# A change to a kernel

A Trainium2 kernel in Tile for eight cores. Each change is traced through the code before it is run; then its result is given, and at the end why.

## The inputs

From the reference program:

~~~python
kernel_name = 'mk_vit_tower_d1_tok_img2048_r4_af148f'
~~~

The reference program's inputs, by name, type and shape, before any split over the cores:

~~~text
x: bfloat16 [8, 256, 64, 2]
L0_tok_log_dt: bfloat16 [256]
L0_tok_log_w_real: bfloat16 [256, 64]
L0_tok_w_imag: bfloat16 [256, 64]
L0_attn_w_q: bfloat16 [512, 2048]
L0_attn_w_k: bfloat16 [512, 512]
L0_attn_w_v: bfloat16 [512, 512]
L0_attn_w_o: bfloat16 [2048, 512]
L0_ffn_select_weight: bfloat16 [8, 512, 8]
L0_ffn_select_mean_diff: bfloat16 [8, 512]
L0_ffn_imp_center: bfloat16 [8]
L0_ffn_imp_slope: bfloat16 [8]
L0_ffn_lora_update: bfloat16 [8, 512, 8]
L0_ffn_lora_degen: bfloat16 [8, 512, 8]
L0_ffn_bias_w: bfloat16 [8, 512]
L0_ffn_debias_w: bfloat16 [8, 512]
~~~

## The kernel

This version passes the check below.

~~~python
import numpy as np
import ml_dtypes
import concourse.bass as bass
import concourse.tile as tile
from concourse import mybir
from concourse.libnrt import PhysicalAddress, get_dma_mask_from_physical, logical_to_physical_core_id
BF = mybir.dt.bfloat16
F32 = mybir.dt.float32
ACT = mybir.ActivationFunctionType
ALU = mybir.AluOpType
AX = mybir.AxisListType
ET = mybir.EngineType
MAGIC = 12582912.0
TWO_PI = 6.283185
def input_shard_spec():
    ax = ("core_a", "core_b", "hbm")
    return {
        "x": (None, ax, None, None),
        "L0_tok_log_dt": (ax,),
        "L0_tok_log_w_real": (ax, None),
        "L0_tok_w_imag": (ax, None),
    }
def bc(ap, axis, n):
    ap = ap.unsqueeze(axis)
    shape = list(ap.shape)
    shape[axis] = n
    return ap.broadcast_to(shape)
def host_consts():
    p = np.arange(128)
    ident = np.eye(128, dtype=np.float32)
    mask = np.where(p[None, :] > p[:, None], np.float32(-1e30), np.float32(0.0))
    mask = np.concatenate([np.zeros((128, 128), np.float32), mask], axis=1)
    ones = np.ones((128, 128), np.float32)
    d = p % 64
    inv = 1.0 / 10000.0 ** (np.arange(0, 128, 2, dtype=np.float64) / 128)
    ang = np.arange(256)[None, :] * inv[d][:, None]
    cos, sin = np.cos(ang), np.sin(ang)
    sgn = np.where(p < 64, 1.0, -1.0)[:, None]
    sc = 1.0 / np.sqrt(128.0)
    sin_s = sin * sgn
    blob = np.concatenate([ident, ones, mask, cos * sc, sin_s * sc, cos, sin], axis=1)
    r = p % 2
    ph = np.zeros((128, 6), np.float64)
    ph[:, 0] = np.where(r == 0, 0.25, 0.0)
    ph[:, 1] = np.where(r == 0, 0.5, 0.25)
    ph[:, 2] = 0.25
    ph[:, 3] = 0.0
    ph[:, 4] = np.where(r == 0, 0.25, 0.5)
    ph[:, 5] = np.where(r == 0, 0.5, -0.25)
    lvec = np.concatenate([np.arange(16) * 8.0, np.arange(8), np.arange(4) * 128.0])
    f = np.zeros((128, 64), np.float64)
    f[:, 0:28] = lvec[None, :]
    f[:, 28:34] = ph
    f[:, 34:40] = ph * TWO_PI
    f[:, 40] = 1e-5
    f[:, 41] = np.float64(TWO_PI) * 0.25
    f[:, 42:50] = 2.0 ** (100 - 28 * np.arange(8))[None, :]
    perm = np.zeros((128, 128), np.float32)
    perm[p ^ 1, p] = np.where(r == 0, -1.0, 1.0)
    blob = np.concatenate([ident, perm, blob[:, 128:]], axis=1)
    return blob.astype(ml_dtypes.bfloat16), f.astype(np.float32)
def kernel(tc, ins, outs):
    nc = tc.nc
    out = outs[0]
    V, S, G, T, SY = nc.vector, nc.scalar, nc.gpsimd, nc.tensor, nc.sync
    x, log_dt, lwr, wim = ins["x"], ins["L0_tok_log_dt"], ins["L0_tok_log_w_real"], ins["L0_tok_w_imag"]
    wq, wk, wv, wo = (ins["L0_attn_w_" + c] for c in "qkvo")
    fsel, fmean, fcen, fslo, fupd, fdeg, fbias, fdeb = (
        ins["L0_ffn_" + n] for n in ("select_weight", "select_mean_diff", "imp_center", "imp_slope",
                                     "lora_update", "lora_degen", "bias_w", "debias_w"))
    cb_np, cf_np = host_consts()
    cb_d = nc.inline_tensor(cb_np)
    cf_d = nc.inline_tensor(cf_np)
    groups = [list(range(8))]
    with (
        tc.sbuf_pool(name="w", bufs=1) as wp,
        tc.sbuf_pool(name="wk", bufs=2) as kp,
        tc.sbuf_pool(name="xs", bufs=8) as xp_,
        tc.sbuf_pool(name="pk", bufs=3) as pk,
        tc.sbuf_pool(name="nsp", bufs=3) as nsp,
        tc.psum_pool(name="sc", bufs=4) as psc,
        tc.psum_pool(name="pt", bufs=1) as ppt,
        tc.psum_pool(name="po", bufs=1) as ppo,
        tc.psum_pool(name="acc", bufs=2) as pac,
    ):
        S.preload_act_table_set("natural_log_exp_and_others")
        ldt = wp.tile([32, 1], BF, name="ldt")
        wrw = wp.tile([32, 64], BF, name="wrw")
        wiw = wp.tile([32, 64], BF, name="wiw")
        xt = wp.tile([128, 2, 128], BF, name="xt")
        cf = wp.tile([128, 64], F32, name="cf")
        cb0 = wp.tile([128, 384], BF, name="cb0")
        cb = wp.tile([128, 1280], BF, name="cb")
        SY.dma_start(out=ldt[:], in_=log_dt[:].unsqueeze(1))
        SY.dma_start(out=wrw[:], in_=lwr[:, :])
        SY.dma_start(out=wiw[:], in_=wim[:, :])
        SY.dma_start(out=cf[:], in_=cf_d[:, :])
        SY.dma_start(out=xt[:], in_=x[:, :, :, :].flatten().rearrange("(t p f) -> p t f", t=2, p=128))
        SY.dma_start(out=cb0[:], in_=cb_d[:, 0:384])
        ident, perm, ones = (cb0[:, 128 * i:128 * i + 128] for i in range(3))
        maskb = cb[:, 0:256]
        cosk, sink, cosq, sinq = (cb[:, 256 + 256 * i:512 + 256 * i] for i in range(4))
        eps = cf[:, 40:41]
        wk_s = wp.tile([128, 4, 512], BF, name="wk_s")
        wv_s = wp.tile([128, 4, 512], BF, name="wv_s")
        wq_s = wp.tile([128, 4, 2048], BF, name="wq_s")
        wo_s = wp.tile([128, 16, 512], BF, name="wo_s")
        SY.dma_start(out=wk_s[:], in_=wk.rearrange("(b p) d -> p b d", p=128))
        SY.dma_start(out=cb[:], in_=cb_d[:, 384:1664])
        SY.dma_start(out=wv_s[:], in_=wv.rearrange("(b p) d -> p b d", p=128))
        for i in range(4):
            SY.dma_start(out=wq_s[:, i, :], in_=wq[128 * i:128 * i + 128, :])
        wf = wp.tile([128, 4, 144], BF, name="wf")
        dg = wp.tile([128, 4, 8, 9], BF, name="dg")
        md = wp.tile([24, 512], BF, name="md")
        rhs72 = wp.tile([72, 512], BF, name="rhs72")
        cs = wp.tile([1, 16], BF, name="cs")
        G.memset(wf[:, :, 72:144], 0.0)
        wfs = wf[:, :, 0:64].rearrange("p b (n s) -> p b n s", n=8)
        wfu = wf[:, :, 72:144].rearrange("p b (n s) -> p b n s", n=8)
        SY.dma_start(out=md[0:8, :], in_=fmean[:, :])
        SY.dma_start(out=md[8:16, :], in_=fdeb[:, :])
        SY.dma_start(out=md[16:24, :], in_=fbias[:, :])
        SY.dma_start(out=cs[:, 0:8], in_=fcen[:].unsqueeze(0))
        SY.dma_start(out=cs[:, 8:16], in_=fslo[:].unsqueeze(0))
        with nc.allow_non_contiguous_dma("ffn weights"):
            for b in range(4):
                sl = slice(128 * b, 128 * b + 128)
                SY.dma_start(out=wfs[:, b], in_=fsel[:, sl, :].rearrange("n p s -> p n s"))
                SY.dma_start(out=wfu[:, b, :, 0:8], in_=fupd[:, sl, :].rearrange("n p s -> p n s"))
        mt = wp.tile([128, 4, 24], BF, name="mt")
        pr = wp.tile([128, 4, 144], BF, name="pr")
        csb = wp.tile([128, 24], F32, name="csb")
        kc = wp.tile([128, 144], F32, name="kc")
        wm = wp.tile([128, 144], F32, name="wm")
        wc = wp.tile([128, 4, 144], BF, name="wc")
        order = tc.manual_schedule(engines={ET.PE, ET.DVE, ET.Activation, ET.Pool})
        order.__enter__()
        w1cm = tc.sbuf_pool(name="w1", bufs=1)
        w1 = w1cm.__enter__()
        identf = w1.tile([32, 32], F32, name="identf")
        G.memset(identf[:], 0.0)
        G.affine_select(out=identf[:], in_=identf[:], pattern=[[-1, 32]], compare_op=ALU.not_equal, fill=1.0,
                        base=0, channel_multiplier=1)
        dt_ = w1.tile([32, 1], F32, name="dt_")
        en = w1.tile([32, 64], F32, name="en")
        S.activation(out=dt_[:], in_=ldt[:], func=ACT.Exp)
        S.activation(out=en[:], in_=wrw[:], func=ACT.Exp)
        nat = w1.tile([32, 4, 64, 2], F32, name="nat")
        w2 = w1.tile([32, 64], F32, name="w2")
        w3 = w1.tile([32, 64], F32, name="w3")
        V.tensor_scalar(nat[:, 1], bc(en[:], 2, 2), dt_[:], -1.0, ALU.mult, ALU.mult)
        V.tensor_scalar(nat[:, 0], bc(wiw[:], 2, 2), dt_[:], 1.0 / (2.0 * np.pi), ALU.mult, ALU.mult)
        G.tensor_tensor(w2[:], en[:], en[:], ALU.mult)
        G.tensor_tensor(w3[:], wiw[:], wiw[:], ALU.mult)
        G.tensor_tensor(w2[:], w2[:], w3[:], ALU.add)
        tps = [(psc, "s")] * 4
        tq = w1.tile([128, 4, 32], F32, name="tq")
        def nat_t(i, eng):
            pool_, tag_ = tps[i]
            tp = pool_.tile([128, 32], F32, name=f"tp{i}", tag=tag_)
            T.transpose(tp[:], nat[:, i].rearrange("h n r -> h (n r)"), identf[:])
            if eng is S:
                S.copy(tq[:, i, :], tp[:])
            else:
                eng.tensor_copy(tq[:, i, :], tp[:])
        nat_t(1, V)
        nat_t(0, V)
        lvec = cf[:, 0:28]
        tt = w1.tile([128, 28, 32], F32, name="tt")
        ee = w1.tile([128, 28, 32], BF, name="ee")
        aa = w1.tile([128, 28, 32], F32, name="aa")
        er_t = w1.tile([128, 32], F32, name="er_t")
        er = er_t[:]
        kk = w1.tile([128, 2, 28, 32], F32, name="kk")
        dd = w1.tile([128, 2, 28, 32], F32, name="dd")
        ss = w1.tile([128, 2, 28, 32], BF, name="ss")
        tab = w1.tile([128, 2, 28, 32], BF, name="tab")
        rng = [(0, 16), (0, 16), (16, 24), (16, 24), (24, 28), (24, 28)]
        def scaled(dst, i, lo, hi, eng):
            eng.tensor_tensor(dst[:, lo:hi, :], bc(tq[:, i, :], 1, hi - lo), bc(lvec[:, lo:hi], 2, 32), ALU.mult)
        def trig(*gs):
            for g in gs:
                lo, hi = rng[g]
                V.tensor_scalar(kk[:, g % 2, lo:hi, :], tt[:, lo:hi, :], cf[:, 28 + g:29 + g], MAGIC, ALU.add, ALU.add)
            for g in gs:
                lo, hi = rng[g]
                V.scalar_tensor_tensor(dd[:, g % 2, lo:hi, :], kk[:, g % 2, lo:hi, :], MAGIC, tt[:, lo:hi, :],
                                       ALU.subtract, ALU.subtract)
        def sin(g):
            lo, hi = rng[g]
            return S.activation(out=ss[:, g % 2, lo:hi, :], in_=dd[:, g % 2, lo:hi, :], func=ACT.Sin,
                                scale=-TWO_PI, bias=cf[:, 34 + g:35 + g])
        scaled(tt, 0, 0, 16, V)
        scaled(aa, 1, 16, 28, G)
        scaled(aa, 1, 0, 16, V)
        scaled(tt, 0, 16, 28, G)
        S.activation(out=er, in_=tq[:, 1, :], func=ACT.Exp)
        S.activation(out=w3[:], in_=w2[:], func=ACT.Ln)
        S.activation(out=w2[:], in_=w3[:], func=ACT.Exp, scale=-1.0)
        S.activation(out=ee[:, 16:28, :], in_=aa[:, 16:28, :], func=ACT.Exp)
        S.activation(out=ee[:, 0:16, :], in_=aa[:, 0:16, :], func=ACT.Exp)
        G.tensor_tensor(nat[:, 2], bc(en[:], 2, 2), bc(w2[:], 2, 2), ALU.mult)
        G.tensor_tensor(nat[:, 3], bc(wiw[:], 2, 2), bc(w2[:], 2, 2), ALU.mult)
        trig(0)
        trig(2, 3)
        trig(4, 5)
        sin(0)
        sin(2)
        z1 = w1.tile([128, 6, 32], F32, name="z1")
        S.activation(out=z1[:, 0, :], in_=dd[:, 0, 17, :], func=ACT.Sin, scale=-TWO_PI, bias=cf[:, 36:37])
        sin(3)
        S.activation(out=z1[:, 1, :], in_=dd[:, 1, 17, :], func=ACT.Sin, scale=-TWO_PI)
        nat_t(2, S)
        nat_t(3, S)
        xps = [ppt.tile([128, 256], BF, name="xps0", tag="pt"), psc.tile([128, 256], BF, name="xps1", tag="s")]
        xdup = w1.tile([128, 2, 2, 64, 2], BF, name="xdup")
        xd = w1.tile([128, 2, 256], BF, name="xd")
        xv = xt[:].rearrange("p t (n r) -> p t n r", r=2)
        for comp in range(2):
            G.tensor_copy(xdup[:, comp], bc(xv[:, :, :, comp], 3, 2))
            for ti in range(2):
                T.transpose(xps[comp][:, 128 * ti:128 * ti + 128],
                            xdup[:, comp, ti].rearrange("p n r -> p (n r)"), ident)
        V.tensor_tensor(tab[:, 0, 0:16, :], ss[:, 0, 0:16, :], ee[:, 0:16, :], ALU.mult)
        xvp = ppo.tile([128, 16, 32], F32, name="xvp", tag="po")
        T.matmul(xvp[:], perm, tab[:, 0, 0:16, :], start=True, stop=True)
        V.tensor_tensor(tab[:, :, 16:24, :], ss[:, :, 16:24, :], bc(ee[:, 16:24, :], 1, 2), ALU.mult)
        sin(4)
        sin(5)
        S.copy(tab[:, 1, 0:16, :], xvp[:])
        for comp in range(2):
            S.copy(xd[:, comp, :], xps[comp][:])
        S.preload_act_table_set("natural_log_exp_and_others")
        NQ = 4
        HQ = 32 // NQ
        zab = [[w1.tile([128, 16, 8, HQ], BF, name=f"z{v}{hh}") for hh in range(NQ)] for v in range(2)]
        def zprod(v, hh):
            hs = slice(HQ * hh, HQ * hh + HQ)
            (G if (v, hh) in ((0, 3), (1, 3), (1, 2)) else V).tensor_tensor(zab[v][hh][:], bc(tab[:, v, 0:16, hs], 2, 8), bc(tab[:, v, 16:24, hs], 1, 16), ALU.mult)
        zprod(0, NQ - 1)
        zprod(1, NQ - 1)
        zprod(1, 2)
        V.tensor_tensor(z1[:, 3, :], z1[:, 0, :], er, ALU.mult)
        V.scalar_tensor_tensor(z1[:, 4, :], z1[:, 1, :], 2.0, er, ALU.mult, ALU.mult)
        V.tensor_scalar(z1[:, 3, :], z1[:, 3, :], -1.0, 2.0, ALU.add, ALU.mult)
        zprod(0, 0)
        fr = w1.tile([128, 4, 32], F32, name="fr")
        V.tensor_tensor(fr[:, 0:2, :], bc(z1[:, 3, :], 1, 2), tq[:, 2:4, :], ALU.mult)
        V.tensor_tensor(fr[:, 2:4, :], bc(z1[:, 4, :], 1, 2), tq[:, 2:4, :], ALU.mult)
        V.tensor_tensor(tab[:, :, 24:28, :], ss[:, :, 24:28, :], bc(ee[:, 24:28, :], 1, 2), ALU.mult)
        fq = w1.tile([128, 2, 32], BF, name="fq")
        V.tensor_tensor(fq[:, 0, :], fr[:, 3, :], fr[:, 0, :], ALU.subtract)
        V.scalar_tensor_tensor(fq[:, 1, :], fr[:, 2, :], -1.0, fr[:, 1, :], ALU.mult, ALU.subtract)
        zprod(1, 0)
        g1 = w1.tile([128, 2, 4, 32], BF, name="g1")
        g2 = w1.tile([128, 2, 4, 32], BF, name="g2")
        gg = w1.tile([128, 2, 4, 32], BF, name="gg")
        V.tensor_tensor(g1[:], tab[:, :, 24:28, :], bc(bc(fq[:, 0, :], 1, 4), 1, 2), ALU.mult)
        V.tensor_tensor(g2[:], tab[:, :, 24:28, :], bc(bc(fq[:, 1, :], 1, 4), 1, 2), ALU.mult)
        V.tensor_tensor(gg[:, 0], g1[:, 0], g2[:, 1], ALU.add)
        V.tensor_tensor(gg[:, 1], g1[:, 1], g2[:, 0], ALU.subtract)
        r1 = w1.tile([128, 8, 4, 32], BF, name="r1")
        r2 = w1.tile([128, 8, 4, 32], BF, name="r2")
        xdv = xd[:].rearrange("p k (c h) -> p k c h", c=8)
        send = wp.tile([128, 8, 4, 32], BF, name="send")
        wps = pac.tile([128, 384], F32, name="wps", tag="acc")
        def rprod(hs):
            V.tensor_tensor(r1[:, :, :, hs], bc(xdv[:, 0, :, hs], 2, 4), bc(gg[:, 0, :, hs], 1, 8), ALU.mult)
            V.tensor_tensor(r2[:, :, :, hs], bc(xdv[:, 1, :, hs], 2, 4), bc(gg[:, 1, :, hs], 1, 8), ALU.mult)
            V.tensor_tensor(r1[:, :, :, hs], r1[:, :, :, hs], r2[:, :, :, hs], ALU.add)
        rprod(slice(0, 16))
        zprod(0, 1)
        zprod(1, 1)
        rprod(slice(16, 32))
        zprod(0, 2)
        for hh in (0, 1, 3, 2):
            pool_, tag_ = tps[hh]
            ps = pool_.tile([128, HQ, 32], F32, name=f"s1_{hh}", tag=tag_)
            for h in range(HQ):
                rhs = r1[:, :, :, HQ * hh + h].rearrange("p c b -> p (c b)")
                for v in range(2):
                    T.matmul(ps[:, h, :], zab[v][hh][:, :, :, h].rearrange("p i j -> p (i j)"), rhs,
                             start=(v == 0), stop=(v == 1))
            if hh == 2:
                mps = ppt.tile([128, 4, 24], BF, name="mps", tag="pt")
                for b in range(4):
                    T.transpose(mps[:, b, :], md[:, 128 * b:128 * b + 128], ident[0:24, 0:24])
                V.tensor_scalar(mt[:], mps[:], -1.0, None, ALU.mult)
                for _ in range(5):
                    T.matmul(wps[:], ident, cb0[:], start=True, stop=True)
            S.copy(send[:, :, :, HQ * hh:HQ * hh + HQ], ps[:].rearrange("p h (c b) -> p c b h", c=8))
        order.__exit__(None, None, None)
        w1cm.__exit__(None, None, None)
        xr = wp.tile([128, 8, 128], BF, name="xr")
        with tc.collective(replica_groups=groups, shared_outs=[xr[:]], sems=1) as cc:
            (recv,) = cc.sems
            inc = cc.remote_dma_broadcast_einops(xr[:], send[:].rearrange("p c b h -> p c (b h)"),
                                                 remote_sem=recv, rearrange="R p S f -> S p R f")
            cc.wait_inc(recv, inc, acquire=[xr[:]])
        xrv = xr[:].rearrange("p r (b h) -> p r b h", b=4)
        xrb = xr[:].rearrange("p r (b h) -> p b r h", b=4)
        xm = wp.tile([128, 4, 256], BF, name="xm")
        sq = wp.tile([128, 4, 256], BF, name="sq")
        xc = wp.tile([128, 4, 256], BF, name="xc")
        s1 = psc.tile([128, 256], F32, name="ln_s1", tag="s")
        for b in range(4):
            T.matmul(s1[:], ones, xrv[:, :, b, :], start=(b == 0), stop=(b == 3))
        first = None
        for b in range(4):
            i_ = V.scalar_tensor_tensor(xm[:, b, :].rearrange("p (r h) -> p r h", r=8),
                                        s1[:].rearrange("p (r h) -> p r h", r=8), -1.0 / 512, xrb[:, b],
                                        ALU.mult, ALU.add)
            first = first or i_
            S.activation(out=sq[:, b, :], in_=xm[:, b, :], func=ACT.Square)
        G.tensor_copy(xc[:].rearrange("p b (r h) -> p b r h", r=8), xrb)
        def after_a2a(ins_):
            tc.add_manual_dep(ins_.ins, first.ins.name, mybir.DependencyInfo(
                mybir.DependencyClass.Sync, mybir.DependencyReason.DATA), reason="load behind the exchange")
        for i in range(4):
            after_a2a(SY.dma_start(out=wo_s[:, 4 * i:4 * i + 4, :],
                                   in_=wo[512 * i:512 * i + 512, :].rearrange("(b p) d -> p b d", p=128)))
            with nc.allow_non_contiguous_dma("ffn weights"):
                after_a2a(SY.dma_start(out=dg[:, i, :, 0:8],
                                       in_=fdeg[:, 128 * i:128 * i + 128, :].rearrange("n p s -> p n s")))
        prs = pr[:, :, 0:64].rearrange("p b (n s) -> p b n s", n=8)
        pru = pr[:, :, 72:144].rearrange("p b (n s) -> p b n s", n=8)
        G.tensor_scalar(wf[:, :, 64:72], mt[:, :, 0:8], 2.0, None, ALU.mult)
        for b in range(4):
            G.tensor_tensor(prs[:, b], wfs[:, b], bc(mt[:, b, 0:8], 2, 8), ALU.mult)
            G.tensor_tensor(pru[:, b], wfu[:, b], bc(mt[:, b, 8:16], 2, 9), ALU.mult)
        G.tensor_tensor(pr[:, :, 64:72], mt[:, :, 0:8], mt[:, :, 0:8], ALU.mult)
        lpcm = tc.sbuf_pool(name="late", bufs=1)
        lp = lpcm.__enter__()
        kT = lp.tile([128, 4, 256], BF, name="kT")
        kR = lp.tile([128, 4, 128], BF, name="kR")
        qA = [lp.tile([128, 2, 128], BF, name=f"qA{i}") for i in range(8)]
        qC = [lp.tile([128, 2, 128], BF, name=f"qC{i}") for i in range(8)]
        qB = [lp.tile([128, 2, 128], BF, name=f"qB{i}") for i in range(8)]
        v_s = [lp.tile([128, 512], BF, name=f"v{i}") for i in range(2)]
        def proj_mm(w, col0):
            ps = psc.tile([128, 2, 256], F32, name="pj", tag="s")
            for j in range(2):
                for b in range(4):
                    T.matmul(ps[:, j, :], w[:, b, col0 + 128 * j:col0 + 128 * j + 128], xm[:, b, :],
                             start=(b == 0), stop=(b == 3))
            xs = xp_.tile([128, 2, 256], BF, name="rp_x")
            S.copy(xs[:], ps[:])
            return xs
        order = tc.manual_schedule(engines={ET.PE, ET.DVE, ET.Activation, ET.Pool})
        order.__enter__()
        wps = psc.tile([128, 384], F32, name="wps2", tag="s")
        for _ in range(2):
            T.matmul(wps[:], ident, cb0[:], start=True, stop=True)
        kps0 = psc.tile([128, 2, 256], F32, name="pj", tag="s")
        s2 = psc.tile([128, 256], F32, name="ln_s2", tag="s")
        s2t = ppo.tile([128, 18], F32, name="ln_s2t", tag="po")
        T.matmul(s2t[:, 2:18], ones[0:1, :], cs[:], start=True, stop=True)
        for b in range(4):
            T.matmul(kps0[:, 0, :], wk_s[:, b, 0:128], xm[:, b, :], start=(b == 0), stop=(b == 3))
        for b in range(4):
            T.matmul(s2[:], ones, sq[:, b, :], start=(b == 0), stop=(b == 3))
        for b in range(4):
            T.matmul(kps0[:, 1, :], wk_s[:, b, 128:256], xm[:, b, :], start=(b == 0), stop=(b == 3))
        for i in range(2):
            for b in range(4):
                T.matmul(s2t[:, i:i + 1], sq[:, b, 128 * i:128 * i + 128], ones[:, 0:1], start=(b == 0), stop=(b == 3))
        rs = wp.tile([128, 256], BF, name="rs")
        lnv1 = wp.tile([128, 258], F32, name="lnv1")
        rt = wp.tile([128, 2], F32, name="rt")
        S.activation(out=lnv1[:, 0:256], in_=s2[:], func=ACT.Ln, bias=eps, scale=1.0 / 512)
        S.activation(out=rs[:], in_=lnv1[:, 0:256], func=ACT.Exp, scale=-0.5)
        tbl = wp.tile([128, 4, 256], BF, name="tbl")
        V.tensor_tensor(tbl[:, 0:2], cb[:, 256:768].rearrange("p (k t) -> p k t", k=2), bc(rs[:], 1, 2), ALU.mult)
        xk = [xp_.tile([128, 2, 256], BF, name="rp_x")]
        S.copy(xk[0][:], kps0[:])
        S.activation(out=lnv1[:, 256:258], in_=s2t[:, 0:2], func=ACT.Ln, bias=eps, scale=1.0 / 512)
        S.activation(out=rt[:], in_=lnv1[:, 256:258], func=ACT.Exp, scale=-0.5)
        S.copy(csb[:, 0:16], s2t[:, 2:18])
        G.tensor_tensor(csb[:, 16:24], csb[:, 0:8], csb[:, 8:16], ALU.mult)
        G.tensor_scalar(csb[:, 8:16], csb[:, 8:16], -1.0, None, ALU.mult)
        xq = {}
        def q_mm(g, i):
            ps = psc.tile([128, 2, 256], F32, name="pj", tag="s")
            for j in range(2):
                c0 = 512 * g + 256 * i + 128 * j
                for b in range(4):
                    T.matmul(ps[:, j, :], wq_s[:, b, c0:c0 + 128], xm[:, b, :], start=(b == 0), stop=(b == 3))
            return ps
        def q_evac(g, i, ps):
            xs = xp_.tile([128, 2, 256], BF, name="rp_x")
            S.copy(xs[:], ps[:])
            xq.setdefault(g, []).append(xs)
        def q_half(g, i):
            q_evac(g, i, q_mm(g, i))
        def q_rope(g, i):
            V.tensor_tensor(qA[2 * g + i][:], xq[g][i][:, :, 0:128], bc(tbl[:, 2, 0:128], 1, 2), ALU.mult)
            V.tensor_tensor(qB[2 * g + i][:], xq[g][i][:, :, 0:128], bc(tbl[:, 3, 0:128], 1, 2), ALU.mult)
        tb3 = wp.tile([128, 128], BF, name="tb3")
        def sign_table():
            S.copy(tb3[0:64], tbl[0:64, 3, 128:256])
            S.activation(out=tb3[64:128], in_=tbl[64:128, 3, 128:256], func=ACT.Copy, scale=-1.0)
        tbq = [lp.tile([128, 2, 128], BF, name=f"tbq{i}") for i in range(8)]
        def q1_tb(g, i):
            xs, tb = xq[g][i], tbq[2 * g + i]
            G.tensor_tensor(tb[0:64], xs[64:128, :, 128:256], bc(tb3[64:128], 1, 2), ALU.mult)
            G.tensor_tensor(tb[64:128], xs[0:64, :, 128:256], bc(tb3[0:64], 1, 2), ALU.mult)
        def q1_mul(g, i, eng):
            eng.tensor_tensor(qC[2 * g + i][:], xq[g][i][:, :, 128:256], bc(tbl[:, 2, 128:256], 1, 2), ALU.mult)
        def q1_add(g, i, eng):
            eng.tensor_tensor(qC[2 * g + i][:], qC[2 * g + i][:], tbq[2 * g + i][:], ALU.add)
        def k_rope(g0, n, eng):
            xs, ks = xk[g0 // 2][:, g0 % 2:g0 % 2 + n], slice(g0, g0 + n)
            ta = kp.tile([128, n, 256], BF, name=f"rp_a{n}")
            tb = kp.tile([128, n, 256], BF, name=f"rp_b{n}")
            eng.tensor_tensor(tb[0:64], xs[64:128], bc(tbl[64:128, 1], 1, n), ALU.mult)
            eng.tensor_tensor(tb[64:128], xs[0:64], bc(tbl[0:64, 1], 1, n), ALU.mult)
            eng.tensor_tensor(ta[:], xs, bc(tbl[:, 0], 1, n), ALU.mult)
            V.tensor_tensor(kT[:, ks, :], ta[:], tb[:], ALU.add)
            V.tensor_copy(kR[0:64, ks, :], kT[64:128, ks, 0:128])
            V.tensor_scalar(kR[64:128, ks, :], kT[0:64, ks, 0:128], -1.0, None, ALU.mult)
        def v_proj():
            for i in range(2):
                ps = psc.tile([128, 512], F32, name="pv", tag="s")
                for b in range(4):
                    T.matmul(ps[:], xm[:, b, 128 * i:128 * i + 128], wv_s[:, b, :], start=(b == 0), stop=(b == 3))
                S.activation(out=v_s[i][:], in_=ps[:], func=ACT.Copy, scale=rt[:, i:i + 1])
        oT = lp.tile([128, 16, 256], BF, name="oT")
        fin = []
        class Ffn:
            def __init__(self, t_, h2):
                self.t, self.h2 = t_, h2
                self.ln = kp.tile([128, 8], F32, name="ln")
                self.mv = kp.tile([128, 2], F32, name="mv")
                self.sm = kp.tile([128, 8, 8], F32, name="sm")
                self.gm = kp.tile([128, 6], F32, name="gm")
                self.fs = kp.tile([128, 144], F32, name="fs")
                self.rstd = self.ln[:, 1:2]
            def hb_copy(self):
                self.hb = kp.tile([128, 512], BF, name="hb")
                (S.copy if self.t else V.tensor_copy)(self.hb[:], self.h2[:])
            def stats(self):
                self.st = kp.tile([128, 6], F32, name="st")
                V.bn_stats(self.st[:], self.h2[:])
            def xpose(self):
                self.xp = [psc.tile([128, 256], BF, name="xp0", tag="s"), psc.tile([128, 256], BF, name="xp1", tag="s")]
                for b in range(4):
                    T.transpose(self.xp[b // 2][:, 128 * (b % 2):128 * (b % 2) + 128],
                                self.hb[:, 128 * b:128 * b + 128], ident)
            def ht_copy(self):
                self.hT = kp.tile([128, 512], BF, name="hT")
                S.copy(self.hT[:, 0:256], self.xp[0][:])
                V.tensor_copy(self.hT[:, 256:512], self.xp[1][:])
            def aggr(self):
                V.bn_aggr(self.mv[:], self.st[:])
                S.activation(out=self.ln[:, 0:1], in_=self.mv[:, 1:2], func=ACT.Ln, bias=eps)
                S.activation(out=self.rstd, in_=self.ln[:, 0:1], func=ACT.Exp, scale=-0.5)
            def proj(self):
                self.fp = psc.tile([128, 144], F32, name="fp", tag="s")
                for b in range(4):
                    T.matmul(self.fp[:], self.hT[:, 128 * b:128 * b + 128], wc[:, b, :], start=(b == 0), stop=(b == 3))
            def norms(self):
                ln, rstd = self.ln, self.rstd
                V.scalar_tensor_tensor(ln[:, 2:3], self.mv[:, 1:2], 512.0, rstd, ALU.mult, ALU.mult)
                G.tensor_scalar(ln[:, 4:5], rstd, 1.0, None, ALU.add)
                G.tensor_scalar(ln[:, 5:6], rstd, -1.0, None, ALU.mult)
                G.tensor_tensor(ln[:, 6:7], self.mv[:, 0:1], rstd, ALU.mult)
                G.tensor_tensor(ln[:, 3:4], self.mv[:, 0:1], ln[:, 5:6], ALU.mult)
            def fs_a(self):
                V.scalar_tensor_tensor(self.fs[:, 0:72], self.fp[:, 0:72], self.rstd, kc[:, 0:72], ALU.mult, ALU.add)
                V.tensor_tensor(self.ln[:, 2:3], self.ln[:, 2:3], self.rstd, ALU.mult)
            def gate1(self):
                sm = self.sm
                self.a2 = kp.tile([128, 8, 8], F32, name="a2")
                fsv = self.fs[:, 0:64].rearrange("p (n s) -> p n s", n=8)
                V.tensor_tensor(self.a2[:], fsv, fsv, ALU.mult)
                V.tensor_scalar(sm[:, 1, :], self.fs[:, 64:72], self.ln[:, 2:3], None, ALU.add)
                V.reciprocal(sm[:, 1, :], sm[:, 1, :])
                V.tensor_reduce(sm[:, 0, :], self.a2[:], AX.X, ALU.add)
                V.tensor_tensor(sm[:, 1, :], sm[:, 1, :], csb[:, 8:16], ALU.mult)
            def gate2(self):
                sm = self.sm
                V.tensor_tensor(sm[:, 0, :], sm[:, 0, :], sm[:, 1, :], ALU.mult)
                V.tensor_tensor(sm[:, 0, :], sm[:, 0, :], csb[:, 16:24], ALU.add)
                S.activation(out=sm[:, 2, :], in_=sm[:, 0, :], func=ACT.Exp)
            def fs_b(self):
                V.scalar_tensor_tensor(self.fs[:, 72:144], self.fp[:, 72:144], self.rstd, kc[:, 72:144],
                                       ALU.mult, ALU.add)
            def pick(self):
                sm, gm = self.sm, self.gm
                V.tensor_scalar(sm[:, 2, :], sm[:, 2, :], 1.0, 1e38, ALU.add, ALU.min, accum_out=gm[:, 0:1])
                V.scalar_tensor_tensor(sm[:, 3, :], sm[:, 2, :], gm[:, 0:1], cf[:, 42:50], ALU.is_le, ALU.mult,
                                       accum_out=gm[:, 1:2])
                V.reciprocal(gm[:, 2:3], gm[:, 0:1])
            def masked(self):
                self.mk = kp.tile([128, 8, 9], BF, name="mk")
                V.scalar_tensor_tensor(self.mk[:], bc(self.sm[:, 3, :], 2, 9), self.gm[:, 1:2],
                                       self.fs[:, 72:144].rearrange("p (n s) -> p n s", n=8), ALU.is_ge, ALU.mult)
            def coefs(self):
                gm, ln = self.gm, self.ln
                V.tensor_scalar(gm[:, 4:5], gm[:, 2:3], ln[:, 5:6], ln[:, 4:5], ALU.mult, ALU.add)
                V.tensor_scalar(gm[:, 5:6], gm[:, 2:3], ln[:, 6:7], ln[:, 3:4], ALU.mult, ALU.add)
            def skip(self):
                gm = self.gm
                self.hx = kp.tile([128, 512], F32, name="hx")
                for c in range(self.t + 1):
                    w_ = slice(256 * c, 256 * c + 512 // (self.t + 1))
                    S.activation(out=self.hx[:, w_], in_=self.h2[:, w_], func=ACT.Identity, scale=gm[:, 4:5],
                                 bias=gm[:, 5:6])
            def mk_t(self):
                self.mkp = psc.tile([72, 128], BF, name="mkp", tag="s")
                T.transpose(self.mkp[:], self.mk[:].rearrange("p n s -> p (n s)"), ident)
            def expert(self):
                mkT = kp.tile([72, 128], BF, name="mkT")
                V.tensor_copy(mkT[:], self.mkp[:])
                self.yp = []
                for c in range(self.t + 1):
                    w_ = slice(256 * c, 256 * c + 512 // (self.t + 1))
                    yp = psc.tile([128, 512 // (self.t + 1)], F32, name="yp", tag="s")
                    T.matmul(yp[:], mkT[:], rhs72[:, w_], start=True, stop=True)
                    self.yp.append(yp)
            def final(self):
                fo = kp.tile([128, 512], BF, name="fo")
                fin.append(fo)
                for c in range(self.t + 1):
                    w_ = slice(256 * c, 256 * c + 512 // (self.t + 1))
                    V.scalar_tensor_tensor(fo[:, w_], self.yp[c][:], self.gm[:, 2:3], self.hx[:, w_], ALU.mult, ALU.add)
        allf = [lp.tile([128, 8, 512], BF, name=f"allf{t_}") for t_ in range(2)]
        cccm = tc.collective(replica_groups=groups, shared_outs=[allf[0][:], allf[1][:]], sems=3)
        def gather(t_, cc):
            tok = slice(128 * t_, 128 * t_ + 128)
            for arm in tc.SwitchCoreId([ET.Pool, ET.SP], n=128):
                rank = arm.logical % 8
                root = arm.logical - rank
                phys = logical_to_physical_core_id(root, arm.node_id_4)
                pa = PhysicalAddress.from_phys(phys, node_id=arm.node_id_4)
                masks = {}
                for r in range(1, 8):
                    src = logical_to_physical_core_id(root + r, arm.node_id_4)
                    masks[r] = get_dma_mask_from_physical(src, phys)
                pieces = [(0, 256, cc.sems[1]), (256, 512, cc.sems[2])] if t_ else [(0, 512, cc.sems[0])]
                if rank:
                    for lo, hi, sem in pieces:
                        cc.remote_dma(allf[t_][:, rank, lo:hi], fin[t_][:, lo:hi], remote_sem=sem,
                                      pid=pa.pnc, routing_id=pa.rid, dma_engine_mask=masks[rank])
                else:
                    if t_ == 0:
                        cc.wait_entry_barrier(synchronizes=[allf[0][:], allf[1][:]])
                    tot = sum(bin(m).count("1") for m in masks.values())
                    SY.dma_start(out=out[0, tok, :], in_=fin[t_][:])
                    for lo, hi, sem in pieces:
                        cc.wait_inc(sem, tot, acquire=[allf[t_][:, 1:8, lo:hi]])
                        SY.dma_start(out=out[1:8, tok, lo:hi].rearrange("c p l -> p c l"),
                                     in_=allf[t_][:, 1:8, lo:hi])
        items = [(t_, g) for t_ in range(2) for g in range(4)]
        prob, trans, acc = {}, {}, {}
        sc = {}
        def sc_mm(i):
            t_, g = items[i]
            nk, hps = 128 * (t_ + 1), 4 // (t_ + 1)
            nm = kp.tile([128, 4], F32, name="nm")
            rsum = kp.tile([128, 4], F32, name="rsum")
            pe = pk.tile([128, 4, nk], BF, name=f"pe{t_}")
            banks = []
            for jj in range(4 // hps):
                sA = psc.tile([128, hps, nk], F32, name="sA", tag="s")
                for j2 in range(hps):
                    j = jj * hps + j2
                    T.matmul(sA[:, j2, :], (qC if t_ else qA)[2 * g + j // 2][:, j % 2, :], kT[:, g, 0:nk],
                             start=True, stop=(t_ == 1))
                    if t_ == 0:
                        T.matmul(sA[:, j2, :], qB[2 * g + j // 2][:, j % 2, :], kR[:, g, 0:nk], start=False, stop=True)
                banks.append([sA, None])
            sc[i] = nm, banks
            prob[i] = pe, rsum
        def te(i, *js):
            t_, g = items[i]
            nk, hps = 128 * (t_ + 1), 4 // (t_ + 1)
            nm, banks = sc[i]
            pe, rsum = prob[i]
            for j in js:
                bank, j2 = banks[j // hps], j % hps
                if bank[1] is None:
                    bank[1] = nsp.tile([128, hps, nk], F32, name="ns", tag="ns")
                sA, ns = bank
                V.tensor_tensor_reduce(ns[:, j2, :], sA[:, j2, :], maskb[:, 256 - nk:256], -1.0, 3.0e38,
                                       ALU.add, ALU.min, nm[:, j:j + 1])
                S.activation(out=pe[:, j, :], in_=ns[:, j2, :], func=ACT.Exp, scale=-1.0,
                             bias=nm[:, j:j + 1], accum_out=rsum[:, j:j + 1])
        def normalise(i):
            pe, rsum = prob[i]
            rinv = kp.tile([128, 4], F32, name="rinv")
            V.reciprocal(rinv[:], rsum[:])
            for j in range(4):
                V.tensor_scalar(pe[:, j, :], pe[:, j, :], rinv[:, j:j + 1], None, ALU.mult)
        def transposes(i):
            t_, g = items[i]
            pe, _ = prob[i]
            pts = pk.tile([128, 4, t_ + 1, 128], BF, name=f"pts{t_}")
            if i < 6:
                SY.dma_start_transpose(out=pts[:].rearrange("p j b q -> p (j b) q"),
                                       in_=pe[:].rearrange("p j k -> p (j k)"))
            else:
                pp = [ppt.tile([128, 4, 128], BF, name="pp0", tag="pt"),
                      psc.tile([128, 4, 128], BF, name="pp1", tag="s")]
                for half in range(2):
                    for jj in range(4):
                        j, blk = 2 * half + jj // 2, jj % 2
                        T.transpose(pp[half][:, jj, :], pe[:, j, 128 * blk:128 * blk + 128], ident)
                pps[i] = pp
            trans[i] = pts
        pps = {}
        def t_evac(i):
            V.tensor_copy(trans[i][:, 0:2].rearrange("p j b q -> p (j b) q"), pps[i][0][:])
            S.copy(trans[i][:, 2:4].rearrange("p j b q -> p (j b) q"), pps[i][1][:])
        def pv(i):
            t_, g = items[i]
            vs, ts = slice(128 * g, 128 * g + 128), slice(128 * t_, 128 * t_ + 128)
            if i == 7:
                for hf in range(2):
                    o0 = (psc if hf else ppo).tile([128, 2, 128], F32, name=f"oh{hf}", tag="s" if hf else "po")
                    for blk in range(2):
                        T.matmul(o0[:], v_s[blk][:, vs], trans[i][:, 2 * hf:2 * hf + 2, blk], start=(blk == 0), stop=(blk == 1))
                    (S.copy if hf else V.tensor_copy)(oT[:, 4 * g + 2 * hf:4 * g + 2 * hf + 2, ts], o0[:])
                return
            o0 = ppo.tile([128, 4, 128], F32, name="o0", tag="po")
            for blk in range(t_ + 1):
                T.matmul(o0[:], v_s[blk][:, vs], trans[i][:, :, blk], start=(blk == 0), stop=(blk == t_))
            S.copy(oT[:, 4 * g:4 * g + 4, ts], o0[:])
        def out_proj(i):
            t_, g = items[i]
            ts = slice(128 * t_, 128 * t_ + 128)
            if g == 0:
                acc[t_] = pac.tile([128, 512], F32, name="h2", tag="acc")
            h2 = acc[t_]
            for h in range(4 * g, 4 * g + 4):
                T.matmul(h2[:], oT[:, h, ts], wo_s[:, h, :], start=(h == 0), stop=(h == 15), skip_group_check=True)
            if g == 0:
                for b in range(4):
                    T.matmul(h2[:, 128 * b:128 * b + 128], xc[:, b, ts], ident,
                             start=False, stop=False, skip_group_check=True)
        q_half(0, 0)
        q_half(0, 1)
        k_rope(0, 1, V)
        V.tensor_tensor(tbl[:, 2:4], cb[:, 768:1280].rearrange("p (k t) -> p k t", k=2), bc(rs[:], 1, 2), ALU.mult)
        q_rope(0, 0)
        q_rope(0, 1)
        sign_table()
        q_half(1, 0)
        q_half(1, 1)
        for i in range(2):
            q1_tb(0, i)
            q1_mul(0, i, G)
            q1_add(0, i, G)
        sc_mm(0)
        k_rope(1, 1, V)
        pk1 = [psc.tile([128, 2, 256], F32, name="pj", tag="s")]
        for j in range(2):
            for b in range(4):
                T.matmul(pk1[0][:, j, :], wk_s[:, b, 256 + 128 * j:384 + 128 * j], xm[:, b, :],
                         start=(b == 0), stop=(b == 3))
        te(0, 0, 1)
        xk.append(xp_.tile([128, 2, 256], BF, name="rp_x"))
        S.copy(xk[1][:], pk1[0][:])
        te(0, 2, 3)
        q_rope(1, 0)
        q_rope(1, 1)
        q_half(2, 0)
        sc_mm(1)
        k_rope(2, 1, V)
        p21 = q_mm(2, 1)
        te(1, 0, 1)
        q_evac(2, 1, p21)
        normalise(0)
        transposes(0)
        te(1, 2, 3)
        q_rope(2, 0)
        q_rope(2, 1)
        for i in range(2):
            q1_tb(1, i)
            q1_mul(1, i, G)
        p30 = q_mm(3, 0)
        kps = ppt.tile([128, 2, 144], F32, name="kps", tag="pt")
        for k_, w_ in enumerate((pr, wf)):
            for b in range(4):
                T.matmul(kps[:, k_], ones, w_[:, b, :], start=(b == 0), stop=(b == 3))
        sc_mm(2)
        q_evac(3, 0, p30)
        k_rope(3, 1, V)
        p31 = q_mm(3, 1)
        te(2, 0, 1)
        q_evac(3, 1, p31)
        normalise(1)
        transposes(1)
        te(2, 2, 3)
        G.tensor_scalar(dg[:, :, :, 8], mt[:, :, 16:24], -1.0, None, ALU.mult)
        for i in range(2):
            q1_tb(2, i)
            q1_mul(2, i, G)
        q_rope(3, 0)
        q_rope(3, 1)
        v_proj()
        sc_mm(3)
        for i in range(2):
            q1_add(1, i, V)
        te(3, 0, 1)
        pv(0)
        sc_mm(4)
        normalise(2)
        transposes(2)
        te(3, 2, 3)
        for i in range(2):
            q1_tb(3, i)
        for i in range(3, 7):
            te(i + 1, 0, 1, 2)
            pv(i - 2)
            out_proj(i - 3)
            normalise(i)
            transposes(i)
            te(i + 1, 3)
            if i == 3:
                for k_ in range(2):
                    q1_add(2, k_, V)
                    q1_mul(3, k_, V)
            if i == 4:
                for k_ in range(2):
                    q1_add(3, k_, V)
            if i + 2 < 8:
                sc_mm(i + 2)
            if i == 5:
                V.tensor_copy(kc[:], kps[:, 0])
                V.tensor_scalar(wm[:], kps[:, 1], 1.0 / 512, None, ALU.mult)
                G.tensor_tensor(wc[:], wf[:], bc(wm[:], 1, 4), ALU.subtract)
                G.memset(kc[:, 72:144].rearrange("p (n s) -> p n s", n=8)[:, :, 8], 1.0)
        f0 = Ffn(0, acc[0])
        t_evac(6)
        f0.hb_copy()
        pv(5)
        out_proj(4)
        normalise(7)
        transposes(7)
        f0.xpose()
        t_evac(7)
        f0.stats()
        pv(6)
        f0.ht_copy()
        f0.aggr()
        out_proj(5)
        dps = ppt.tile([72, 512], BF, name="dps", tag="pt")
        for b in range(4):
            T.transpose(dps[:, 128 * b:128 * b + 128], dg[:, b].rearrange("p n s -> p (n s)"), ident)
        f0.proj()
        f0.norms()
        pv(7)
        f0.fs_a()
        f0.gate1()
        f0.gate2()
        f0.fs_b()
        V.tensor_copy(rhs72[:], dps[:])
        out_proj(6)
        f0.pick()
        f0.masked()
        f0.mk_t()
        f0.coefs()
        f0.skip()
        out_proj(7)
        f0.expert()
        f1 = Ffn(1, acc[1])
        f0.final()
        f1.hb_copy()
        f1.stats()
        f1.xpose()
        f1.ht_copy()
        f1.aggr()
        f1.proj()
        f1.norms()
        f1.fs_a()
        f1.gate1()
        f1.gate2()
        f1.fs_b()
        f1.pick()
        f1.masked()
        f1.mk_t()
        f1.coefs()
        f1.skip()
        f1.expert()
        f1.final()
        order.__exit__(None, None, None)
        cc = cccm.__enter__()
        gather(0, cc)
        gather(1, cc)
        cccm.__exit__(None, None, None)
        lpcm.__exit__(None, None, None)
~~~

## The check

Each version is built for the chip and then run in the instruction-level simulator with its race detector on. The run must end, and the outputs must be finite and agree with the reference within bounds. A version can fail by a data race, a semaphore race, a deadlock, NaN or inf, wrong values, a read of memory that it has not written, or a refusal by the build. The simulator fills memory that was never written with NaN and refuses most reads of bytes that still belong to an earlier tile. Tile gives a tile its slot at its first write; tiles of one tag take their slots in the order in which the code first writes them, while other ready work may be reordered; a deadlock over slots is found when the kernel is built. The race detector takes semaphore waits and drains, with what follows from them, as order. Queue order serves between TensorE's matmuls and transposes, except in the row-tile case below; on another engine it does not order a compute instruction's write after an earlier compute instruction's read, whatever the distance. It also counts as data races, when nothing orders them, two engines on one PSUM bank and 32-partition quadrant, reads included; two matmuls from different row tiles of one tiling mode into one bank and quadrant; and two Pool instructions in which different Q7 cores both read or both write the same 16 partitions, the cores being counted from each operand's start partition. A wait on an engine's compute instruction covers its earlier compute instructions. Most reads of SBUF or PSUM bytes last written under another tensor's name are refused, padding included.

## Change 1, to the kernel above

~~~diff
--- before.py
+++ after.py
@@ -597,7 +597,7 @@
             t_, g = items[i]
             pe, _ = prob[i]
             pts = pk.tile([128, 4, t_ + 1, 128], BF, name=f"pts{t_}")
-            if i < 6:
+            if i < 5:
                 SY.dma_start_transpose(out=pts[:].rearrange("p j b q -> p (j b) q"),
                                        in_=pe[:].rearrange("p j k -> p (j k)"))
             else:
@@ -630,12 +630,13 @@
         def out_proj(i):
             t_, g = items[i]
             ts = slice(128 * t_, 128 * t_ + 128)
-            if g == 0:
-                acc[t_] = pac.tile([128, 512], F32, name="h2", tag="acc")
+            if i == 0:
+                acc[0] = pac.tile([128, 512], F32, name="h2", tag="acc")
             h2 = acc[t_]
             for h in range(4 * g, 4 * g + 4):
-                T.matmul(h2[:], oT[:, h, ts], wo_s[:, h, :], start=(h == 0), stop=(h == 15), skip_group_check=True)
-            if g == 0:
+                T.matmul(h2[:], oT[:, h, ts], wo_s[:, h, :], start=(i == 0 and h == 0), stop=(h == 15),
+                         skip_group_check=True)
+            if i == 0:
                 for b in range(4):
                     T.matmul(h2[:, 128 * b:128 * b + 128], xc[:, b, ts], ident,
                              start=False, stop=False, skip_group_check=True)
@@ -697,6 +698,7 @@
         for i in range(2):
             q1_tb(2, i)
             q1_mul(2, i, G)
+            q1_add(2, i, G)
         q_rope(3, 0)
         q_rope(3, 1)
         v_proj()
@@ -711,63 +713,66 @@
         te(3, 2, 3)
         for i in range(2):
             q1_tb(3, i)
+            q1_mul(3, i, G)
+            q1_add(3, i, G)
         for i in range(3, 7):
             te(i + 1, 0, 1, 2)
+            if i == 4:
+                V.tensor_copy(kc[:], kps[:, 0])
+                V.tensor_scalar(wm[:], kps[:, 1], 1.0 / 512, None, ALU.mult)
+                G.tensor_tensor(wc[:], wf[:], bc(wm[:], 1, 4), ALU.subtract)
+                G.memset(kc[:, 72:144].rearrange("p (n s) -> p n s", n=8)[:, :, 8], 1.0)
             pv(i - 2)
             out_proj(i - 3)
             normalise(i)
             transposes(i)
             te(i + 1, 3)
-            if i == 3:
-                for k_ in range(2):
-                    q1_add(2, k_, V)
-                    q1_mul(3, k_, V)
-            if i == 4:
-                for k_ in range(2):
-                    q1_add(3, k_, V)
+            if i == 6:
+                t_evac(5)
+                pv(5)
             if i + 2 < 8:
                 sc_mm(i + 2)
-            if i == 5:
-                V.tensor_copy(kc[:], kps[:, 0])
-                V.tensor_scalar(wm[:], kps[:, 1], 1.0 / 512, None, ALU.mult)
-                G.tensor_tensor(wc[:], wf[:], bc(wm[:], 1, 4), ALU.subtract)
-                G.memset(kc[:, 72:144].rearrange("p (n s) -> p n s", n=8)[:, :, 8], 1.0)
+            if i == 4:
+                acc[1] = pac.tile([128, 512], F32, name="h2", tag="acc")
+                T.matmul(acc[1][:], maskb[:, 0:128], cb[:, 0:512], start=True, stop=False, skip_group_check=True)
+                for b in range(4):
+                    T.matmul(acc[1][:, 128 * b:128 * b + 128], xc[:, b, 128:256], ident,
+                             start=False, stop=False, skip_group_check=True)
         f0 = Ffn(0, acc[0])
         t_evac(6)
         f0.hb_copy()
-        pv(5)
         out_proj(4)
         normalise(7)
         transposes(7)
+        t_evac(7)
+        pv(6)
         f0.xpose()
-        t_evac(7)
         f0.stats()
-        pv(6)
         f0.ht_copy()
         f0.aggr()
-        out_proj(5)
         dps = ppt.tile([72, 512], BF, name="dps", tag="pt")
         for b in range(4):
             T.transpose(dps[:, 128 * b:128 * b + 128], dg[:, b].rearrange("p n s -> p (n s)"), ident)
+        pv(7)
+        V.tensor_copy(rhs72[:], dps[:])
         f0.proj()
         f0.norms()
-        pv(7)
+        out_proj(5)
         f0.fs_a()
         f0.gate1()
         f0.gate2()
         f0.fs_b()
-        V.tensor_copy(rhs72[:], dps[:])
         out_proj(6)
         f0.pick()
         f0.masked()
-        f0.mk_t()
         f0.coefs()
         f0.skip()
         out_proj(7)
+        f0.mk_t()
         f0.expert()
         f1 = Ffn(1, acc[1])
+        f1.hb_copy()
         f0.final()
-        f1.hb_copy()
         f1.stats()
         f1.xpose()
         f1.ht_copy()
~~~

### Trace

1. Hunks in order.
- `transposes`: `if i < 5:` sends item 5 to the PE branch, so `pp0` (pool `ppt`, tag "pt", one slot) and `pp1` (tag "s", four slots) gain a use, and `pps[5]` appears.
- `out_proj`: the tile, the start flag and the xc matmuls now happen only for `i == 0`.
- `q1_add(2, i, G)`, `q1_mul(3, i, G)` and `q1_add(3, i, G)` move from DVE to Pool, and earlier.
- The kc/wm/wc block moves from i=5 to i=4.
- `t_evac(5)` and `pv(5)` run inside i=6.
- `acc[1]` is created at i=4 with a priming matmul and the xc matmuls.
- The tail is reordered: t_evac(7), pv(6), pv(7), the rhs72 copy, out_proj(5), `mk_t` and f1.hb_copy.

2. Is the priming value zero? The final blob is ident, perm, ones, a 256-column mask, then four 256-column tables: 1664 columns. `cb` holds columns 384 to 1663, so `maskb[:, 0:128]` is the zeros block. The moving operand `cb[:, 0:512]` contains -1e30 in bf16, which is finite, so each product is a signed zero. `T.matmul(acc[1][:], maskb[:, 0:128], cb[:, 0:512], start=True, ...)` writes 512 fp32 columns, exactly one bank, from SBUF bf16 operands of 128 partitions. It gives zero and sets every written bit.

3. Do later matmuls in that bank accumulate? The four xc matmuls have `start=False`. In `out_proj(4)`, `start=(i == 0 and h == 0)` is false at h=0, and no later start touches the bank. For t_=0, i=0, h=0 starts once, and i=1..3 add h=4..15. Each sum has 16 heads plus xc once, with xc columns 128:256 for t_=1. The Trainium skill's PSUM page says a first_mm matmul clears bits over its own bank only, and acc[0] is in another slot, so acc[0]'s open group is untouched.

4. Slots of "acc" (two): `wps`, then acc[0], then acc[1]. acc[1] takes the slot of `wps`, whose matmuls ended before the exchange. This closes.

5. Tag "pt" has one slot. First writes are xps0, mps, kps, pp0(5), pp0(6), pp0(7), dps. pp0(5) needs kps read: `V.tensor_copy(kc[:], kps[:, 0])` and the wm line now run at i=4, before `transposes(5)` at i=5. wm is written by DVE before Pool's wc, and the kc memset comes after the kc copy; `f0.proj` is far later.

6. pp0(6) is the doubtful one. In trip i=6 the code is te(7,0,1,2), pv(4), out_proj(3), normalise(6), transposes(6), te(7,3), t_evac(5), pv(5). The writer of pp0(6) comes before the reader that frees pp0(5). Is that a cycle? PE stops at transposes(6) until DVE has done `V.tensor_copy(trans[5][:, 0:2]..., pps[5][0][:])`. Before it DVE has te(7,0,1,2), normalise(6) and te(7,3). te(7,...) reads sA from sc_mm(7), issued on PE at i=5. normalise(6) needs rsum(6) from the ScalarE exponentials of te(6). None reads transposes(6).

7. ScalarE before its half of t_evac(5): the exponentials of item 7 and pv(4)'s `S.copy(oT...)`; pv(4) precedes transposes(6) on PE, and its pts(4) comes from the DMA. The `ns` tag has three slots freed by the exponentials. pts(5) is first written in t_evac(5), with three slots for items 4, 5, 6. pe(7) takes the slot of pe(4), last read by the transpose DMA of i=4. So DVE and ScalarE reach t_evac(5) without PE, and transposes(6) then proceeds. With the order kept per engine there is no cycle. How `manual_schedule` treats listed engines against one another is not printed; a single total order over all four would make this slot wait unsatisfiable. That remains the chief risk.

8. Tag "s", four slots, from i=3: sA5a, sA5b, sA6a, sA6b, pp1(5), sA7a, sA7b, pp1(6), pp1(7), xp0, xp1, oh1, fp, mkp, yp. pp1(5) needs sA5a, freed by te(5,0,1). sA7a needs sA5b, freed by te(5,3) at i=4. sA7b needs sA6a, freed by te(6,0,1). pp1(6) needs sA6b, freed by te(6,3). pp1(7) can take the slot of sA7a, freed by te(7,0,1) in i=6. xp0 and xp1 can take those of sA7b and pp1(5), freed by te(7,3) and t_evac(5). oh1 needs pp1(6), t_evac(6); fp needs pp1(7), t_evac(7); mkp needs xp0 and yp needs xp1, both freed by ht_copy. f1's xp0 and xp1 follow oh1 and fp, read by pv(7)'s copy and by fs_b. Each release precedes its writer in the code.

9. Tail. pp0(7) follows t_evac(6); dps follows t_evac(7). Tag "po" passes from pv(6), evacuated by ScalarE, to pv(7). pts(7) takes the slot of pts(4), last read by pv(4). `rhs72` is written before `expert`. out_proj(5) follows pv(5) in i=6, and out_proj(7) follows pv(7). mk_t after out_proj(7) still has `masked` before it.

10. f1.hb_copy is on ScalarE and reads acc[1] after out_proj(7); `f1.stats` reads the same bank on DVE. Two engines on a bank collide unless ordered, and Tile serializes same-bank access between engines. `fin` still receives f0's tile first, since f0.final precedes f1.final.

11. Pool additions. Each is a bf16 SBUF tensor_tensor on 128 partitions with no PSUM operand. `q1_add` reads tbq, whose halves `q1_tb` writes with starts 0 and 64, so cores differ from those of a full-height read. The skill's GPSIMD page says consecutive Pool instructions do not order the cores and asks for a semaphore wait. Those are tracked dependencies between tiles, for which Tile makes every semaphore. For the two reads of `xq[3][i]` by q1_tb and q1_mul, the intervening order is the one printed for groups 0 and 2: both q1_tb halves, then q1_mul; any wait between those two reads is Tile's and is not printed.

12. Consumers: sc_mm(6) at i=4 reads qC[4], qC[5]; sc_mm(7) at i=5 reads qC[6], qC[7]. Both mul/add pairs precede the loop, so each qC holds its full sum, added once, as the DVE calls are removed.

13. Weighing. Arithmetic, written bits and the remaining slots close. The riskiest new access is pp0(6)'s first write before `t_evac(5)` in the code; it closes because DVE's work up to that tensor_copy needs nothing from transposes(6). The forecast is a pass, with a build-time slot deadlock as the main alternative.

Verdict before the run: it passes the check (chance of passing: 69 in 100).

### Result

The version passed the check.

## Why change 1 passed

A near version deadlocked:

~~~text
concourse.bass_interp.DeadlockException: Deadlock detected!
Tile pp0_943 (needed by I-945, InstMatmult from kernel.py::609) is waiting for a slot of tag 'pt' of pool 'pt' (bufs=1); all of that tag's slots are held by kps_707.
If the tiles on a line above must be live at the same time, raise bufs= for their tag or give some of them another tag.
Core 0, ins I-946, InstMatmult from kernel.py::609 deadlocked waiting for instruction I-945, InstMatmult from kernel.py::609 to start in instruction I-946
Core 0, ins I-947, InstMatmult from kernel.py::609 deadlocked waiting for instruction I-946, InstMatmult from kernel.py::609 to start in instruction I-947
[cut]
~~~

From that version to this one:

~~~diff
--- before.py
+++ after.py
@@ -718,4 +718,9 @@
         for i in range(3, 7):
             te(i + 1, 0, 1, 2)
+            if i == 4:
+                V.tensor_copy(kc[:], kps[:, 0])
+                V.tensor_scalar(wm[:], kps[:, 1], 1.0 / 512, None, ALU.mult)
+                G.tensor_tensor(wc[:], wf[:], bc(wm[:], 1, 4), ALU.subtract)
+                G.memset(kc[:, 72:144].rearrange("p (n s) -> p n s", n=8)[:, :, 8], 1.0)
             pv(i - 2)
             out_proj(i - 3)
@@ -739,8 +744,4 @@
         out_proj(4)
         normalise(7)
-        V.tensor_copy(kc[:], kps[:, 0])
-        V.tensor_scalar(wm[:], kps[:, 1], 1.0 / 512, None, ALU.mult)
-        G.tensor_tensor(wc[:], wf[:], bc(wm[:], 1, 4), ALU.subtract)
-        G.memset(kc[:, 72:144].rearrange("p (n s) -> p n s", n=8)[:, :, 8], 1.0)
         transposes(7)
         t_evac(7)
~~~

Tag "pt" has one slot, so the first write of `pp0` for item 5 must wait until every read of `kps` has run. Both reads are on DVE: `V.tensor_copy(kc[:], kps[:, 0])` and `V.tensor_scalar(wm[:], kps[:, 1], 1.0 / 512, None, ALU.mult)`. This version issues them under `if i == 4:`, before `transposes(5)` in trip i=5, and nothing before them on DVE needs item 5's PE transposes.

The near version had the same two lines after `normalise(7)`. Earlier steps on DVE need item 5's PE transposes, among them two in trip i=6: `te(7, 0, 1, 2)` reads the scores of `sc_mm(7)`, which stands behind `transposes(5)` on PE, and `t_evac(5)` reads `pps[5][0]`. They wait for the PE transposes; those wait for the slot of `kps`; the reads that free it stand behind both steps on DVE.

The message prints the slot half: `pp0_943`, needed by I-945, waits for tag 'pt', whose only slot is held by `kps_707`. The DVE half follows from the code, since the printed part does not show it. The `pp0` is item 5's: tiles of one tag are first written in code order, and it is the first to follow `kps`.

The rule is one slot plus fixed order per engine, from `bufs=1`, `manual_schedule` and the message. Tile found the near version's fault while building, so nothing of it reaches a chip.

The trace in hindsight. The forecast was right. Step 5 decided it: it put the reads of `kps` at i=4 before `transposes(5)`, the very order that the near version lacks. Step 13 ranked `pp0(6)` as riskiest instead; no run shows that place failing. 

The pass settles step 7's doubt about one total order over all four engines: `transposes(6)` precedes `t_evac(5)` in the code, shares the one slot of "pt", and did not deadlock. Step 7 said plainly that this handling is not printed. Step 11 rested on waits of Tile that are not printed for the Pool reads of `xq[3][i]`; the race detector reported no race there, and no run on a chip is shown.

To carry over. When a tile joins a tag with one slot under a manual schedule, list the reads that free the earlier tile and check that none of them stands, on its engine, behind an instruction that needs the new tile or work queued behind that tile's writer.
